# First version of a fused cross-attention plus routed two-expert FFN kernel in raw Bass, with hand-written semaphores, split-bf16 scores and token sorting by expert

A Trainium2 kernel in raw Bass, reviewed for correctness before it was run.

## The reference

~~~python
import numpy as np
import jax
import jax.numpy as jnp
def _softmax(x, axis=-1):
    return jax.nn.softmax(x, axis=axis)
def _gelu(x):
    return jax.nn.gelu(x, approximate=True)
def _silu(x):
    return jax.nn.silu(x)
def _sigmoid(x):
    return jax.nn.sigmoid(x)
def _layernorm(x, axis=-1, eps=1e-05):
    m = jnp.mean(x, axis=axis, keepdims=True)
    v = jnp.var(x, axis=axis, keepdims=True)
    return (x - m) / jnp.sqrt(v + eps)
def _scatter_add(tgt, idx, src, axis=0):
    return tgt.at[idx].add(src)
def _segment_sum(src, seg, n):
    return jax.ops.segment_sum(src, seg, n)
kernel_name = 'mk_xattn_ffn_d1_seqx_r4_1576ee'
def setup_inputs(seed: int=0):
    np.random.seed(seed)
    _w = jnp.asarray
    def _rec_inputs():
        import jax
        import jax.numpy as jnp
        _rk = jax.random.key(seed)
        x = 7.22e-05 + 1 * jax.random.normal(jax.random.fold_in(_rk, 1), (32, 128, 512), jnp.float32)
        _lenS = 128 - jax.random.randint(jax.random.fold_in(_rk, 7), (32,), 0, max(1, 128 // 4) + 1, jnp.int32)
        _lenS2 = 128 - jax.random.randint(jax.random.fold_in(_rk, 8), (32,), 0, max(1, 128 // 4) + 1, jnp.int32)
        _ctx_2048P = jax.random.normal(jax.random.fold_in(_rk, 11), (32, 16, 512), jnp.float32)
        _ctx_2048c = jax.random.dirichlet(jax.random.fold_in(_rk, 511), 0.3 * jnp.ones((16,), jnp.float32), (32, 128))
        _ctx_2048t = jnp.einsum('bsk,bkd->bsd', _ctx_2048c, _ctx_2048P)
        _ctx_2048t = _ctx_2048t * jax.lax.rsqrt(jnp.mean(jnp.square(_ctx_2048t)) + 1e-12) * 0.953939
        ctx_2048 = 4.13588e-05 + 0.999923 * (_ctx_2048t + 0.3 * jax.random.normal(jax.random.fold_in(_rk, 611), (32, 128, 512), jnp.float32))
        return (x, ctx_2048)
    x, ctx_2048 = _rec_inputs()
    def _L0_xattn_setup():
        import jax, jax.numpy as jnp
        import numpy as np
        N_HEAD = 8
        key = jax.random.key(seed)
        k1, k2, k3 = jax.random.split(key, 3)
        b, d, m = (4, 256, 512)
        c, n = (256, 512)
        q = jax.random.normal(k1, (b, d, m), dtype=jnp.float32)
        k = jax.random.normal(k2, (d // d * b, d, n), dtype=jnp.float32).reshape(b, d, n)
        v = jax.random.normal(k3, (b, c, n), dtype=jnp.float32)
        return {'q': q, 'k': k, 'v': v}
    _L0_xattn_all = _L0_xattn_setup()
    _L0_xattn_in = {k: v for k, v in _L0_xattn_all.items() if k in ()}
    del _L0_xattn_all
    def _L0_ffn_setup():
        import jax, jax.numpy as jnp
        import numpy as np
        DIM = 512
        HIDDEN = 2048
        NUM_EXPERTS = 2
        BATCH, SEQ = (4, 256)
        key = jax.random.key(seed)
        k1, k2, k3, k4 = jax.random.split(key, 4)
        x = jax.random.normal(k1, (BATCH, SEQ, DIM), dtype=jnp.float32)
        w_router = jax.random.normal(k2, (NUM_EXPERTS, DIM), dtype=jnp.float32) * (1.0 / np.sqrt(DIM))
        w_fc = jax.random.normal(k3, (NUM_EXPERTS, HIDDEN, DIM), dtype=jnp.float32) * (1.0 / np.sqrt(DIM))
        w_proj = jax.random.normal(k4, (NUM_EXPERTS, DIM, HIDDEN), dtype=jnp.float32) * (1.0 / np.sqrt(HIDDEN))
        return {'x': x, 'w_router': w_router, 'w_fc': w_fc, 'w_proj': w_proj}
    _L0_ffn_all = _L0_ffn_setup()
    _L0_ffn_in = {k: v for k, v in _L0_ffn_all.items() if k in ('w_router', 'w_fc', 'w_proj')}
    del _L0_ffn_all
    return {'x': x, 'ctx_2048': ctx_2048, 'L0_ffn_w_router': _L0_ffn_in['w_router'], 'L0_ffn_w_fc': _L0_ffn_in['w_fc'], 'L0_ffn_w_proj': _L0_ffn_in['w_proj']}
def reference(x, ctx_2048, L0_ffn_w_router, L0_ffn_w_fc, L0_ffn_w_proj):
    import jax
    import jax.numpy as jnp
    def _L0_xattn_ref(q, k, v):
        import jax, jax.numpy as jnp
        import numpy as np
        N_HEAD = 8
        b, d, m = q.shape
        c = v.shape[1]
        h = N_HEAD
        qh = q.reshape(b * h, d // h, m)
        kh = k.reshape(b * h, d // h, -1)
        vh = v.reshape(b * h, c // h, -1)
        scale = 1.0 / jnp.sqrt(jnp.asarray(d // h, dtype=q.dtype))
        qk = jnp.einsum('bdm,bdn->bmn', qh, kh) * scale
        sm = jax.nn.softmax(qk, axis=-1)
        ret = jnp.einsum('bmn,bcn->bcm', sm, vh)
        return ret.reshape(b, c, m)
    def _L0_ffn_ref(x, w_router, w_fc, w_proj):
        import jax, jax.numpy as jnp
        import numpy as np
        DIM = 512
        HIDDEN = 2048
        NUM_EXPERTS = 2
        BATCH, SEQ = (4, 256)
        bsz, seq, dim = x.shape
        num_experts = w_router.shape[0]
        x_flat = x.reshape(-1, dim)
        logits = x_flat @ w_router.T
        probs = jax.nn.softmax(logits, axis=-1)
        top_idx = jnp.argmax(probs, axis=-1)
        top_weight = jnp.take_along_axis(probs, top_idx[:, None], axis=1)[:, 0]
        h = jnp.einsum('nd,ehd->enh', x_flat, w_fc)
        a = jnp.square(jnp.where(h >= 0, h, 0.5 * h))
        expert_out = jnp.einsum('enh,edh->end', a, w_proj)
        mask = (top_idx[None, :] == jnp.arange(num_experts)[:, None]).astype(x.dtype)
        out = jnp.einsum('end,en->nd', expert_out, mask * top_weight[None, :])
        return out.reshape(bsz, seq, dim)
    x = x + _L0_xattn_ref(_layernorm(x, axis=-1), ctx_2048, ctx_2048)
    x = x + _L0_ffn_ref(_layernorm(x, axis=-1), L0_ffn_w_router, L0_ffn_w_fc, L0_ffn_w_proj)
    return x
_drawn_inputs = setup_inputs
def setup_inputs(seed=0):
    import zlib
    import numpy as np
    out = dict(_drawn_inputs(seed))
    spreads = {}
    factors = {}
    for name, (base, spread) in spreads.items():
        noise = np.random.default_rng([zlib.crc32(name.encode()), seed]).standard_normal(out[name].shape)
        drawn = base * np.exp(spread * noise) if base else spread * noise
        out[name] = jnp.asarray(drawn.astype(out[name].dtype))
    for name, factor in factors.items():
        out[name] = (out[name] * factor).astype(out[name].dtype)
    return out
~~~

## The kernel

A first version; none has passed the check yet.

The kernel runs both residual layers in one program on five hand-synchronised engines. Attention is software-pipelined over 32 batches. Scores use a three-way bf16 split stacked along the contraction, and the row maximum is folded in as two extra contraction rows. Each batch's second layernorm statistics, router difference and token number travel with the row into a DRAM buffer sorted by expert. A second phase then runs one expert per 128-row tile and scatters the result back. Weight transposes are hidden inside the attention loop, and the second phase reuses the first phase's SBUF.

~~~python
from contextlib import ExitStack
import concourse.bass as bass
from concourse import mybir
ALU = mybir.AluOpType
ACT = mybir.ActivationFunctionType
AX = mybir.AxisListType
F32 = mybir.dt.float32
BF16 = mybir.dt.bfloat16
I32 = mybir.dt.int32
P = 128
def wait(eng, sem, value):
    if not isinstance(value, int) or value > 0:
        eng.wait_ge(sem, value)
def build_program(nc, x, ctx, w_router, w_fc, w_proj, out):
    NB, D, M = x.shape
    H = 8
    DH = D // H
    NCH = M // P
    GH = 4
    NG = H // GH
    NQ = NG * NCH
    NE, HID, _ = w_fc.shape
    NTOK = NB * D
    CAP = NTOK + P
    NT = CAP // P
    KC = M // P
    HS = HID // 512
    ROW = M + 4
    LEAD = 3
    SPLIT = 6
    KR = SPLIT * DH
    EPS = 1e-5
    SCALE = 1.0 / float(DH) ** 0.5
    RING = 3
    K_PART = [0, 1, 0, 1, 2, 0]
    Q_PART = [0, 0, 1, 1, 0, 2]
    assert D == P and M == 512 and NQ == H and NB == NE * HID // P
    sorted_rows = nc.dram_tensor("sorted_rows", (CAP, ROW), F32, kind="Internal").ap()
    wproj_t = nc.dram_tensor("wproj_t", (P, NE, HID // P, M), F32, kind="Internal").ap()
    x_dh = x.rearrange("b (h d) m -> b d h m", d=DH)
    ctx_dh = ctx.rearrange("b (h d) m -> b d h m", d=DH)
    wfc_rows = w_fc.rearrange("e (r p) d -> (e r) p d", p=P)
    wpr_rows = w_proj.rearrange("e (r p) n -> (e r) p n", p=P)
    def wfc_block(n):
        return wfc_rows[n]
    def wpr_block(n):
        return wpr_rows[n // 4, :, bass.ds((n % 4) * 512, 512)]
    with ExitStack() as outer:
        def sem(name):
            return outer.enter_context(nc.semaphore(name))
        def psum(name, shape):
            return outer.enter_context(nc.psum_tensor(name, shape, F32))
        def keep(name, shape, dt):
            return outer.enter_context(nc.sbuf_tensor(name, shape, dt))
        bank = [psum(f"bank{i}", [P, 512]) for i in range(8)]
        s_bank, st_bank, o_bank, m_bank = bank[0:2], bank[2:4], bank[4:6], bank[6:8]
        ident = keep("ident", [P, P], F32)
        left_mark = keep("left_mark", [P, 1], F32)
        left_mark2 = keep("left_mark2", [P, 1], F32)
        neghalf = keep("neghalf", [P, 1], F32)
        expert_of = keep("expert_of", [1, NT], I32)
        wfc_sb = keep("wfc_sb", [P, NE, KC, HID], F32)
        inner = ExitStack()
        def sb(name, shape, dt):
            return inner.enter_context(nc.sbuf_tensor(name, shape, dt))
        kst = sb("kst", [P, RING, H, M], BF16)
        qst = sb("qst", [P, RING, H, M], BF16)
        probs = sb("probs", [P, 4, GH, M], F32)
        x_in = sb("x_in", [P, M], F32)
        c_in = sb("c_in", [P, M], F32)
        x_res = sb("x_res", [P, M], F32)
        kparts = sb("kparts", [P, 3, M], BF16)
        qparts = sb("qparts", [P, 3, M], BF16)
        krest = sb("krest", [P, M], F32)
        qrest = sb("qrest", [P, M], F32)
        qf = sb("qf", [P, M], F32)
        vt = sb("vt", [P, H, NCH, 2 * DH], F32)
        vt_next = sb("vt_next", [P, RING, H, NCH, DH], F32)
        max_head = sb("max_head", [P, LEAD * NCH], F32)
        maxes = sb("maxes", [P, H * NCH], F32)
        cparts = sb("cparts", [H * NCH, 2, P], BF16)
        crest = sb("crest", [H * NCH, P], F32)
        o_sb = sb("o_sb", [P, NG, M], F32)
        o_norm = sb("o_norm", [P, NCH, D], F32)
        rsum = sb("rsum", [P, NCH, GH], F32)
        row = sb("row", [P, ROW], F32)
        xln = sb("xln", [P, M], F32)
        prod = sb("prod", [P, M], F32)
        wr = sb("wr", [P, NE, M], F32)
        wdiff = sb("wdiff", [P, M], F32)
        stats1 = sb("stats1", [P, 6], F32)
        mv1 = sb("mv1", [P, 2], F32)
        ve1 = sb("ve1", [P, 1], F32)
        rstd1 = sb("rstd1", [P, 1], F32)
        stats2 = sb("stats2", [P, 6], F32)
        mv2 = sb("mv2", [P, 2], F32)
        ve2 = sb("ve2", [P, 1], F32)
        rstd2 = sb("rstd2", [P, 1], F32)
        ldiff = sb("ldiff", [P, 1], F32)
        to_one = sb("to_one", [P, 1], BF16)
        upper = sb("upper", [P, P], BF16)
        ones = sb("ones", [P, P], BF16)
        count1 = sb("count1", [P, 1], F32)
        ident_i = sb("ident_i", [P, 1], I32)
        token = sb("token", [P, 1], F32)
        neg_a = sb("neg_a", [P, 1], F32)
        neg_b = sb("neg_b", [P, 1], F32)
        slot = sb("slot", [P, 1], I32)
        pad_row = sb("pad_row", [P, ROW], F32)
        pad_slot = sb("pad_slot", [P, 1], I32)
        pad_f = sb("pad_f", [P, 1], F32)
        starts_i = sb("starts_i", [1, NT], I32)
        starts = sb("starts", [1, NT], F32)
        wst = [sb("wst0", [P, 512], F32), sb("wst1", [P, 512], F32)]
        wpr_out = sb("wpr_out", [P, NCH, P], F32)
        inner.close()
        second = outer.enter_context(ExitStack())
        def sb2(name, shape, dt):
            return second.enter_context(nc.sbuf_tensor(name, shape, dt))
        wpr_sb = sb2("wpr_sb", [P, NE, HID // P, M], F32)
        rows_in = sb2("rows_in", [P, 2, ROW], F32)
        f_ln = sb2("f_ln", [P, M], F32)
        f_lnt = sb2("f_lnt", [P, KC, P], F32)
        half_h = sb2("half_h", [P, 2, 512], F32)
        leaky = sb2("leaky", [P, 2, 512], F32)
        act = sb2("act", [P, 2, 512], F32)
        act_t = sb2("act_t", [P, HID // P, P], F32)
        absd = sb2("absd", [P, 1], F32)
        negd = sb2("negd", [P, 1], F32)
        expd = sb2("expd", [P, 1], F32)
        den = sb2("den", [P, 1], F32)
        top_w = sb2("top_w", [P, 1], F32)
        y_out = sb2("y_out", [P, M], F32)
        y_token = sb2("y_token", [P, 1], I32)
        h_bank, at_bank, y_bank, xt_bank = bank[0:2], bank[2:4], bank[4], bank[5]
        x_loaded, c_loaded, res_loaded = sem("x_loaded"), sem("c_loaded"), sem("res_loaded")
        wr_loaded = sem("wr_loaded")
        wst_loaded = [sem("wst_loaded0"), sem("wst_loaded1")]
        const_a, const_ready = sem("const_a"), sem("const_ready")
        v_const = sem("v_const")
        wdiff_ready = sem("wdiff_ready")
        k1_done, krest_done, k2_done, k3_done = (sem(n) for n in ("k1_done", "krest_done", "k2_done", "k3_done"))
        q1_done, qrest_done, q2_done, q3_done = (sem(n) for n in ("q1_done", "qrest_done", "q2_done", "q3_done"))
        stats1_done, mv1_done, ve1_done, rstd1_done, q_done = (
            sem(n) for n in ("stats1_done", "mv1_done", "ve1_done", "rstd1_done", "q_done"))
        k_stacked, q_stacked = sem("k_stacked"), sem("q_stacked")
        scored, maxed, head_copied = sem("scored"), sem("maxed"), sem("head_copied")
        max_t, c1_done, crest_done, c2_done, c_stacked = (
            sem(n) for n in ("max_t", "c1_done", "crest_done", "c2_done", "c_stacked"))
        shifted, exped, pv_done = sem("shifted"), sem("exped"), sem("pv_done")
        v_t, v_moved, v_half = sem("v_t"), sem("v_moved"), [sem("v_half0"), sem("v_half1")]
        o_moved = [sem("o_moved0"), sem("o_moved1")]
        o_t = [sem("o_t0"), sem("o_t1")]
        rsum_done = [sem("rsum_done0"), sem("rsum_done1")]
        o_normed = [sem("o_normed0"), sem("o_normed1")]
        o_back, mid_done = sem("o_back"), sem("mid_done")
        stats2_done, mv2_done, ve2_done, rstd2_done = (
            sem(n) for n in ("stats2_done", "mv2_done", "ve2_done", "rstd2_done"))
        xln_done, ldiff_done, one_done, ranked, nega_done, negb_done = (
            sem(n) for n in ("xln_done", "ldiff_done", "one_done", "ranked", "nega_done", "negb_done"))
        slot_done, count_done, token_done, row_done, scattered = (
            sem(n) for n in ("slot_done", "count_done", "token_done", "row_done", "scattered"))
        pad_a, pad_done, table_a, table_done, padded = (
            sem(n) for n in ("pad_a", "pad_done", "table_a", "table_done", "padded"))
        w_t = [sem("w_t0"), sem("w_t1")]
        w_moved = [sem("w_moved0"), sem("w_moved1")]
        wpr_stored = sem("wpr_stored")
        wpr_loaded, rows_loaded = sem("wpr_loaded"), sem("rows_loaded")
        f_ln_done, f_t, f_t_moved = sem("f_ln_done"), sem("f_t"), sem("f_t_moved")
        h_done, half_done, leaky_done, act_done, a_t, a_t_moved = (
            sem(n) for n in ("h_done", "half_done", "leaky_done", "act_done", "a_t", "a_t_moved"))
        negd_done, absd_done, expd_done, den_done, top_done = (
            sem(n) for n in ("negd_done", "absd_done", "expd_done", "den_done", "top_done"))
        y_psum, y_done, y_stored = sem("y_psum"), sem("y_done"), sem("y_stored")
        y_summed, count_init, passed = sem("y_summed"), sem("count_init"), sem("passed")
        scalar_left, vector_left = sem("scalar_left"), sem("vector_left")
        def has(b):
            return not isinstance(b, int) or 0 <= b < NB
        def iterations(eng, emit):
            for it in range(-3, 1):
                emit(it)
            with eng.Fori(1, NB - 4) as it:
                emit(it)
            for it in range(NB - 4, NB + 1):
                emit(it)
        def tiles(eng, emit):
            emit(0)
            with eng.Fori(1, NT) as i:
                emit(i)
        def score_head(it, s):
            return (it + 1, s + LEAD) if s < H - LEAD else (it + 2, s + LEAD - H)
        def settled(eng):
            eng.sem_inc(passed, 1)
        block = outer.enter_context(nc.Block())
        @block.sync
        def _(sp):
            sp.dma_start(wr[:, :, :], w_router.partition_broadcast(P)).then_inc(wr_loaded, 16)
            def load_inputs(b):
                wait(sp, krest_done, b)
                wait(sp, k1_done, b)
                wait(sp, v_t, b)
                sp.dma_start(c_in[:, :], ctx_dh[b]).then_inc(c_loaded, 16)
                wait(sp, q_done, b)
                sp.dma_start(x_in[:, :], x_dh[b]).then_inc(x_loaded, 16)
            load_inputs(0)
            for kind, block_of in ((0, wfc_block), (1, wpr_block)):
                sp.dma_start(wst[kind][:, :], block_of(0)).then_inc(wst_loaded[kind], 16)
            def step(it):
                if has(it + 2):
                    b = it + 2
                    wait(sp, shifted, (b - RING + 1) * NQ * GH)
                    settled(sp)
                    wait(sp, k3_done, b + 1)
                    for n, part in enumerate(K_PART):
                        if part == 0:
                            wait(sp, k1_done, b + 1)
                        if part == 1:
                            wait(sp, k2_done, b + 1)
                        sp.dma_start(kst[n * DH:(n + 1) * DH, b % RING, :, :],
                                     kparts[:, part, :]).then_inc(k_stacked, 16)
                if has(it - 1):
                    wait(sp, mid_done, it - 1)
                    sp.dma_start(x_res[:, :], x[it - 1]).then_inc(res_loaded, 16)
                if has(it + 2):
                    wait(sp, q1_done, b + 1)
                    wait(sp, q2_done, b + 1)
                    wait(sp, q3_done, b + 1)
                    settled(sp)
                    for n, part in enumerate(Q_PART):
                        sp.dma_start(qst[n * DH:(n + 1) * DH, b % RING, :, :],
                                     qparts[:, part, :]).then_inc(q_stacked, 16)
                if has(it) and has(it + 1):
                    sp.wait_ge(w_t[0], it + 1)
                    sp.dma_start(wst[0][:, :], wfc_block(it + 1)).then_inc(wst_loaded[0], 16)
                if has(it):
                    sp.wait_ge(w_moved[1], it + 1)
                    e, r, s = it // 16, (it // 4) % 4, it % 4
                    sp.dma_start(wproj_t[:, e, bass.ds(s * 4, 4), bass.ds(r * P, P)],
                                 wpr_out[:, :, :]).then_inc(wpr_stored, 16)
                    if has(it + 1):
                        sp.wait_ge(w_t[1], it + 1)
                        sp.dma_start(wst[1][:, :], wpr_block(it + 1)).then_inc(wst_loaded[1], 16)
                if has(it + 1):
                    b = it + 1
                    for n, made in ((0, c1_done), (1, c2_done)):
                        sp.wait_ge(made, b + 1)
                        sp.dma_start(qst[KR + n:KR + n + 1, b % RING, :, :],
                                     cparts[:, n, :]).then_inc(c_stacked, 16)
                if has(it + 4):
                    load_inputs(it + 4)
            iterations(sp, step)
            sp.wait_ge(scalar_left, 1)
            sp.wait_ge(vector_left, 1)
            sp.wait_ge(wpr_stored, 16 * NB)
            sp.wait_ge(scattered, 16 * NB)
            sp.wait_ge(padded, 16)
            sp.dma_start(rows_in[:, 0, :], sorted_rows[0:P, :]).then_inc(rows_loaded, 16)
            sp.wait_ge(rows_loaded, 16)
            sp.dma_start(rows_in[:, 1, :], sorted_rows[P:2 * P, :]).then_inc(rows_loaded, 16)
            for e in range(NE):
                for s in range(4):
                    sp.dma_start(wpr_sb[:, e, 4 * s:4 * s + 4, :],
                                 wproj_t[:, e, 4 * s:4 * s + 4, :]).then_inc(wpr_loaded, 16)
            with sp.Fori(2, NT) as i:
                sp.wait_ge(y_done, i - 1)
                sp.wait_ge(rows_loaded, 16 * i)
                sp.dma_start(rows_in[:, i % 2, :], sorted_rows[bass.ds(i * P, P), :]).then_inc(rows_loaded, 16)
        @block.gpsimd
        def _(pool):
            pool.memset(ident[:, :], 0.0).then_inc(const_a, 1)
            pool.memset(upper[:, :], 1.0).then_inc(const_a, 1)
            pool.memset(ones[:, :], 1.0).then_inc(const_ready, 1)
            pool.memset(neghalf[:, :], -0.5).then_inc(const_ready, 1)
            pool.wait_ge(const_a, 2)
            pool.affine_select(out=ident[:, :], in_=ident[:, :], compare_op=ALU.not_equal, fill=1.0, base=0,
                               pattern=[[-1, P]], channel_multiplier=1).then_inc(const_ready, 1)
            pool.affine_select(out=upper[:, :], in_=upper[:, :], compare_op=ALU.is_gt, fill=0.0, base=0,
                               pattern=[[1, P]], channel_multiplier=-1).then_inc(const_ready, 1)
            pool.iota(ident_i[:, :], pattern=[[0, 1]], base=0, channel_multiplier=1).then_inc(const_ready, 1)
            pool.iota(starts_i[:, :], pattern=[[P, NT]], base=0, channel_multiplier=0).then_inc(const_ready, 1)
            pool.wait_ge(const_ready, 6)
            def power(dst, var, tmp, have, mid, done, b):
                pool.wait_ge(have, b + 1)
                settled(pool)
                pool.tensor_scalar(tmp[:, :], var, EPS, None, ALU.add).then_inc(mid, 1)
                pool.wait_ge(mid, b + 1)
                pool.tensor_tensor(dst[:, :], tmp[:, :], neghalf[:, :], ALU.pow).then_inc(done, 1)
            def values(b, g):
                wait(pool, pv_done, NQ * (b - 1) + NCH * (g + 1))
                pool.wait_ge(v_moved, b + 1)
                pool.tensor_copy(vt[:, g * GH:(g + 1) * GH, :, 0:DH],
                                 vt_next[:, b % RING, g * GH:(g + 1) * GH, :, :]).then_inc(v_half[g], 1)
            def step(it):
                if has(it):
                    values(it, 1)
                if has(it + 3):
                    b = it + 3
                    pool.wait_ge(k1_done, b + 1)
                    wait(pool, k2_done, b)
                    pool.tensor_tensor(krest[:, :], c_in[:, :], kparts[:, 0, :], ALU.subtract).then_inc(krest_done, 1)
                    power(rstd1, mv1[:, 1:2], ve1, mv1_done, ve1_done, rstd1_done, b)
                    pool.wait_ge(k2_done, b + 1)
                    pool.wait_ge(krest_done, b + 1)
                    pool.tensor_tensor(kparts[:, 2, :], krest[:, :], kparts[:, 1, :], ALU.subtract).then_inc(k3_done, 1)
                if has(it + 1):
                    values(it + 1, 0)
                if has(it - 1):
                    power(rstd2, mv2[:, 1:2], ve2, mv2_done, ve2_done, rstd2_done, it - 1)
                if has(it + 3):
                    pool.wait_ge(q1_done, b + 1)
                    wait(pool, q2_done, b)
                    pool.tensor_tensor(qrest[:, :], qf[:, :], qparts[:, 0, :], ALU.subtract).then_inc(qrest_done, 1)
                    pool.wait_ge(q2_done, b + 1)
                    pool.wait_ge(qrest_done, b + 1)
                    pool.tensor_tensor(qparts[:, 2, :], qrest[:, :], qparts[:, 1, :], ALU.subtract).then_inc(q3_done, 1)
                if has(it - 1):
                    pool.wait_ge(slot_done, it)
                    pool.wait_ge(row_done, it)
                    settled(pool)
                    pool.indirect_dma_start(
                        out=sorted_rows[:, :], out_offset=bass.IndirectOffsetOnAxis(ap=slot[:, 0:1], axis=0),
                        in_=row[:, :], in_offset=None).then_inc(scattered, 16)
            iterations(pool, step)
            pool.wait_ge(pad_done, 1)
            pool.indirect_dma_start(
                out=sorted_rows[:, :], out_offset=bass.IndirectOffsetOnAxis(ap=pad_slot[:, 0:1], axis=0),
                in_=pad_row[:, :], in_offset=None).then_inc(padded, 16)
            with pool.Fori(0, NT) as i:
                pool.wait_ge(y_done, i + 1)
                settled(pool)
                pool.indirect_dma_start(
                    out=out[:, :], out_offset=bass.IndirectOffsetOnAxis(ap=y_token[:, 0:1], axis=0),
                    in_=y_out[:, :], in_offset=None, bounds_check=NTOK - 1, oob_is_err=False).then_inc(y_stored, 16)
            pool.wait_ge(y_stored, 16 * NT)
        @block.scalar
        def _(sc):
            def exps(b, q):
                for hh in range(GH):
                    n = (b * NQ + q) * GH + hh
                    sc.wait_ge(shifted, n + 1)
                    if hh == 0:
                        wait(sc, pv_done, b * NQ + q - 3)
                    nc.scalar.activation(probs[:, q % 4, hh, :], st_bank[hh % 2][:, :], ACT.Exp,
                                         scale=SCALE).then_inc(exped, 1)
            def step(it):
                for s in range(NQ):
                    if s == 0 and has(it - 1):
                        o_evac(it - 1, 1)
                    if s < NQ - 1 and has(it):
                        exps(it, s + 1)
                    if s == NQ - 1 and has(it + 1):
                        exps(it + 1, 0)
                    b = it + 3
                    if s == 0 and has(it):
                        sc.wait_ge(w_t[0], it + 1)
                        nc.scalar.activation(wfc_sb[:, it // 16, :, bass.ds((it % 16) * P, P)],
                                             m_bank[0][:, :].rearrange("p (k n) -> p k n", k=KC),
                                             ACT.Copy).then_inc(w_moved[0], 1)
                    if s == 2 and has(b):
                        sc.wait_ge(c_loaded, 16 * (b + 1))
                        wait(sc, k_stacked, 16 * SPLIT * b)
                        nc.scalar.activation(kparts[:, 0, :], c_in[:, :], ACT.Copy).then_inc(k1_done, 1)
                    if s == 3 and has(b):
                        sc.wait_ge(q_done, b + 1)
                        wait(sc, q_stacked, 16 * SPLIT * b)
                        nc.scalar.activation(qparts[:, 0, :], qf[:, :], ACT.Copy).then_inc(q1_done, 1)
                    if s == 4 and has(b):
                        sc.wait_ge(krest_done, b + 1)
                        nc.scalar.activation(kparts[:, 1, :], krest[:, :], ACT.Copy).then_inc(k2_done, 1)
                    if s == 4 and has(it):
                        sc.wait_ge(w_t[1], it + 1)
                        wait(sc, wpr_stored, 16 * it)
                        nc.scalar.activation(wpr_out[:, :, :],
                                             m_bank[0][:, :].rearrange("p (k n) -> p k n", k=NCH),
                                             ACT.Copy).then_inc(w_moved[1], 1)
                    if s == 4 and has(it):
                        o_evac(it, 0)
                    if s == 6 and has(b):
                        sc.wait_ge(qrest_done, b + 1)
                        nc.scalar.activation(qparts[:, 1, :], qrest[:, :], ACT.Copy).then_inc(q2_done, 1)
                    if s == 6 and has(b):
                        sc.wait_ge(v_t, b + 1)
                        wait(sc, v_half[1], b - RING + 1)
                        nc.scalar.activation(
                            vt_next[:, b % RING, :, :, :].rearrange("p h c d -> p c h d"),
                            m_bank[0][:, :].rearrange("p (c d h) -> p c h d", c=NCH, h=H),
                            ACT.Copy).then_inc(v_moved, 1)
            def o_evac(b, g):
                sc.wait_ge(pv_done, NQ * b + NCH * (g + 1))
                wait(sc, o_t[g], b)
                nc.scalar.activation(o_sb[:, g, :], o_bank[g][:, :], ACT.Copy).then_inc(o_moved[g], 1)
            iterations(sc, step)
            nc.scalar.activation(left_mark[:, :], neghalf[:, :], ACT.Copy).then_inc(scalar_left, 1)
            sc.wait_ge(vector_left, 1)
            def tile(i):
                sc.wait_ge(absd_done, i + 1)
                nc.scalar.activation(expd[:, :], absd[:, :], ACT.Exp, scale=-1.0).then_inc(expd_done, 1)
                for hs in range(HS):
                    n = i * HS + hs
                    sc.wait_ge(h_done, n + 1)
                    nc.scalar.activation(half_h[:, hs % 2, :], h_bank[hs % 2][:, :], ACT.Copy,
                                         scale=0.5).then_inc(half_done, 1)
                    sc.wait_ge(leaky_done, n + 1)
                    wait(sc, a_t, n - 1)
                    nc.scalar.activation(act[:, hs % 2, :], leaky[:, hs % 2, :], ACT.Square).then_inc(act_done, 1)
            tiles(sc, tile)
        @block.tensor
        def _(pe):
            pe.wait_ge(const_ready, 6)
            pe.wait_ge(v_const, 2)
            def transposed(b, src, dst, done):
                for k in range(NCH):
                    last = nc.tensor.transpose(dst[:, k * P:(k + 1) * P], src[:, k * P:(k + 1) * P], ident[:, :])
                last.then_inc(done, 1)
            def score(b, h, j):
                n = (b * H + h) * NCH + j
                if h == 0 and j == 0:
                    pe.wait_ge(k_stacked, 16 * SPLIT * (b + 1))
                    pe.wait_ge(q_stacked, 16 * SPLIT * (b + 1))
                wait(pe, maxed, n - 1)
                nc.tensor.matmul(s_bank[j % 2][:, :], qst[0:KR, b % RING, h, j * P:(j + 1) * P],
                                 kst[0:KR, b % RING, h, :], start=True, stop=True).then_inc(scored, 1)
            def shift(b, q, hh):
                n = (b * NQ + q) * GH + hh
                h, c = (q // NCH) * GH + hh, q % NCH
                if q == 0 and hh == 0:
                    pe.wait_ge(c_stacked, 32 * (b + 1))
                wait(pe, exped, n - 1)
                nc.tensor.matmul(st_bank[hh % 2][:, :], kst[0:KR + 2, b % RING, h, c * P:(c + 1) * P],
                                 qst[0:KR + 2, b % RING, h, :], start=True, stop=True).then_inc(shifted, 1)
            def product(b, q):
                g, c = q // NCH, q % NCH
                pe.wait_ge(exped, (b * NQ + q + 1) * GH)
                if c == 0:
                    pe.wait_ge(v_half[g], b + 1)
                    wait(pe, o_moved[g], b)
                for hh in range(GH):
                    last = nc.tensor.matmul(o_bank[g][32 * hh:32 * hh + 32, :], vt[:, g * GH + hh, c, :],
                                            probs[:, q % 4, hh, :], start=(c == 0), stop=(c == NCH - 1))
                last.then_inc(pv_done, 1)
            def made(n):
                return min(n, NB) if isinstance(n, int) else n
            def step(it):
                for s in range(NQ):
                    sb_, sh = score_head(it, s)
                    tb, tq = (it, s + 1) if s < NQ - 1 else (it + 1, 0)
                    for j in range(NCH):
                        if has(tb):
                            shift(tb, tq, j)
                        if has(sb_):
                            score(sb_, sh, j)
                    if has(it):
                        product(it, s)
                    if s == 0 and has(it):
                        pe.wait_ge(wst_loaded[0], 16 * (it + 1))
                        wait(pe, v_moved, made(it + 3))
                        wait(pe, count_done, it - 1)
                        transposed(it, wst[0], m_bank[0], w_t[0])
                    if s == 1 and has(it - 1):
                        pe.wait_ge(o_moved[1], it)
                        pe.wait_ge(o_normed[0], it)
                        transposed(it - 1, o_sb[:, 1, :], m_bank[1], o_t[1])
                    if s == 3 and has(it - 1):
                        pe.wait_ge(o_normed[1], it)
                        for k in range(NCH):
                            last = nc.tensor.transpose(m_bank[1][:, k * P:(k + 1) * P], o_norm[:, k, :], ident[:, :])
                        last.then_inc(o_back, 1)
                    if s == 4 and has(it):
                        pe.wait_ge(wst_loaded[1], 16 * (it + 1))
                        pe.wait_ge(w_moved[0], it + 1)
                        transposed(it, wst[1], m_bank[0], w_t[1])
                    if s == 5 and has(it):
                        pe.wait_ge(o_moved[0], it + 1)
                        wait(pe, mid_done, it)
                        transposed(it, o_sb[:, 0, :], m_bank[1], o_t[0])
                    if s == 5 and has(it + 1):
                        pe.wait_ge(maxed, (it + 2) * H * NCH)
                        pe.wait_ge(head_copied, it + 2)
                        wait(pe, w_moved[1], it + 1)
                        wait(pe, v_moved, made(it + 3))
                        wait(pe, count_done, it - 1)
                        nc.tensor.transpose(m_bank[0][0:H * NCH, 0:P], maxes[:, :], ident[:, :]).then_inc(max_t, 1)
                    if s == 6 and has(it + 3):
                        pe.wait_ge(c_loaded, 16 * (it + 4))
                        wait(pe, crest_done, it + 2)
                        wait(pe, v_moved, it + 3)
                        transposed(it + 3, c_in, m_bank[0], v_t)
                    if s == 7 and has(it - 1):
                        pe.wait_ge(one_done, it)
                        wait(pe, w_moved[1], made(it + 1))
                        wait(pe, crest_done, made(it + 2))
                        wait(pe, v_moved, made(it + 4))
                        nc.tensor.matmul(m_bank[0][:, 0:1], upper[:, :], to_one[:, :], start=True, stop=True)
                        nc.tensor.matmul(m_bank[0][:, 1:2], ones[:, :], to_one[:, :], start=True,
                                         stop=True).then_inc(ranked, 1)
            iterations(pe, step)
            pe.wait_ge(scalar_left, 1)
            pe.wait_ge(vector_left, 1)
            pe.wait_ge(table_done, 1)
            def flip(i):
                pe.wait_ge(f_ln_done, i + 1)
                wait(pe, f_t_moved, i)
                transposed(i, f_ln, xt_bank, f_t)
            def tile(i, more=True):
                e = pe.value_load(expert_of[0:1, bass.ds(i, 1)], min_val=0, max_val=NE - 1)
                def up(hs):
                    n = i * HS + hs
                    wait(pe, leaky_done, n - 1)
                    for k in range(KC):
                        last = nc.tensor.matmul(h_bank[hs % 2][:, :], f_lnt[:, k, :],
                                                wfc_sb[:, e, k, hs * 512:(hs + 1) * 512],
                                                start=(k == 0), stop=(k == KC - 1))
                    last.then_inc(h_done, 1)
                def turn(hs):
                    n = i * HS + hs
                    pe.wait_ge(act_done, n + 1)
                    wait(pe, a_t_moved, n - 1)
                    transposed(i, act[:, hs % 2, :], at_bank[hs % 2], a_t)
                def down(hs):
                    pe.wait_ge(a_t_moved, i * HS + hs + 1)
                    if hs == 0:
                        wait(pe, y_done, i)
                    for k in range(4 * hs, 4 * hs + 4):
                        last = nc.tensor.matmul(y_bank[:, :], act_t[:, k, :], wpr_sb[:, e, k, :],
                                                start=(k == 0), stop=(k == HID // P - 1))
                    if hs == HS - 1:
                        last.then_inc(y_psum, 1)
                pe.wait_ge(f_t_moved, i + 1)
                up(0)
                up(1)
                turn(0)
                up(2)
                turn(1)
                up(3)
                turn(2)
                if isinstance(i, int) and i == 0:
                    pe.wait_ge(wpr_loaded, 16 * 4 * NE)
                down(0)
                turn(3)
                down(1)
                if more:
                    flip(i + 1)
                down(2)
                down(3)
            flip(0)
            tile(0)
            with pe.Fori(1, NT - 1) as i:
                tile(i)
            tile(NT - 1, more=False)
        @block.vector
        def _(dve):
            nc.vector.memset(kst[KR:KR + 2, :, :, :], 1.0).then_inc(v_const, 1)
            nc.vector.memset(vt[:, :, :, DH:2 * DH], 1.0).then_inc(v_const, 1)
            nc.vector.memset(count1[:, :], 0.0).then_inc(count_init, 1)
            nc.vector.memset(pad_row[:, :], 0.0).then_inc(pad_a, 1)
            dve.wait_ge(const_ready, 6)
            nc.vector.tensor_copy(token[:, :], ident_i[:, :]).then_inc(count_init, 1)
            nc.vector.tensor_copy(starts[:, :], starts_i[:, :]).then_inc(table_a, 1)
            dve.wait_ge(wr_loaded, 16)
            nc.vector.tensor_tensor(wdiff[:, :], wr[:, 1, :], wr[:, 0, :], ALU.subtract).then_inc(wdiff_ready, 1)
            dve.wait_ge(count_init, 2)
            dve.wait_ge(wdiff_ready, 1)
            def norm(b, g):
                dve.wait_ge(o_t[g], b + 1)
                got = m_bank[1][:, :].rearrange("p (j h r) -> p j h r", j=NCH, h=GH)
                nc.vector.reciprocal(rsum[:, :, :], got[:, :, :, DH]).then_inc(rsum_done[g], 1)
                dve.wait_ge(rsum_done[g], b + 1)
                nc.vector.tensor_tensor(
                    o_norm[:, :, g * GH * DH:(g + 1) * GH * DH].rearrange("p j (h r) -> p j h r", h=GH),
                    got[:, :, :, 0:DH], rsum[:, :, :].unsqueeze(3).to_broadcast([P, NCH, GH, DH]),
                    ALU.mult).then_inc(o_normed[g], 1)
            def maxima(b, h):
                for j in range(NCH):
                    dve.wait_ge(scored, (b * H + h) * NCH + j + 1)
                    dst = max_head if h < LEAD else maxes
                    nc.vector.reduce_max(dst[:, h * NCH + j:h * NCH + j + 1], s_bank[j % 2][:, :],
                                         AX.X).then_inc(maxed, 1)
            def step(it):
                for s in range(NQ):
                    if s == 0 and has(it + 1):
                        wait(dve, max_t, it + 1)
                        dve.wait_ge(maxed, (it + 1) * H * NCH + LEAD * NCH)
                        nc.vector.tensor_copy(maxes[:, 0:LEAD * NCH], max_head[:, :]).then_inc(head_copied, 1)
                        dve.wait_ge(head_copied, it + 2)
                    b, h = score_head(it, s)
                    if has(b):
                        maxima(b, h)
                    if s == 1 and has(it - 1):
                        norm(it - 1, 1)
                    if s == 2 and has(it + 3):
                        b = it + 3
                        dve.wait_ge(x_loaded, 16 * (b + 1))
                        nc.vector.bn_stats(stats1[:, :], x_in[:, :]).then_inc(stats1_done, 1)
                        dve.wait_ge(stats1_done, b + 1)
                        wait(dve, ve1_done, b)
                        settled(dve)
                        nc.vector.bn_aggr(mv1[:, :], stats1[:, :]).then_inc(mv1_done, 1)
                    if s == 3 and has(it + 3):
                        b = it + 3
                        dve.wait_ge(rstd1_done, b + 1)
                        wait(dve, q1_done, b)
                        wait(dve, qrest_done, b)
                        nc.vector.tensor_scalar(qf[:, :], x_in[:, :], mv1[:, 0:1], rstd1[:, 0:1], ALU.subtract,
                                                ALU.mult).then_inc(q_done, 1)
                    if s == 3 and has(it - 1):
                        middle(it - 1)
                    if s == 4 and has(it - 1):
                        route(it - 1)
                    if s == 5 and has(it):
                        norm(it, 0)
                    if s == 5 and has(it + 1):
                        shifts(it + 1)
                    if s == 7 and has(it - 1):
                        place(it - 1)
            def middle(b):
                dve.wait_ge(o_back, b + 1)
                dve.wait_ge(res_loaded, 16 * (b + 1))
                wait(dve, scattered, 16 * b)
                nc.vector.tensor_tensor(row[:, 0:M], m_bank[1][:, :], x_res[:, :], ALU.add).then_inc(mid_done, 1)
                dve.wait_ge(mid_done, b + 1)
                nc.vector.bn_stats(stats2[:, :], row[:, 0:M]).then_inc(stats2_done, 1)
                dve.wait_ge(stats2_done, b + 1)
                settled(dve)
                nc.vector.bn_aggr(row[:, M:M + 2], stats2[:, :]).then_inc(mv2_done, 1)
            def route(b):
                dve.wait_ge(rstd2_done, b + 1)
                nc.vector.tensor_scalar(xln[:, :], row[:, 0:M], row[:, M:M + 1], row[:, M + 1:M + 2], ALU.subtract,
                                        ALU.mult).then_inc(xln_done, 1)
                dve.wait_ge(xln_done, b + 1)
                nc.vector.tensor_tensor_reduce(out=prod[:, :], in0=xln[:, :], in1=wdiff[:, :], scale=1.0,
                                               scalar=0.0, op0=ALU.mult, op1=ALU.add,
                                               accum_out=row[:, M + 2:M + 3]).then_inc(ldiff_done, 1)
                dve.wait_ge(ldiff_done, b + 1)
                wait(dve, ranked, b)
                nc.vector.tensor_scalar(to_one[:, :], row[:, M + 2:M + 3], 0.0, None, ALU.is_gt).then_inc(one_done, 1)
            def shifts(b):
                dve.wait_ge(max_t, b + 1)
                wait(dve, c_stacked, 32 * b)
                top = m_bank[0][0:H * NCH, 0:P]
                nc.vector.tensor_scalar(cparts[:, 0, :], top, -1.0, None, ALU.mult).then_inc(c1_done, 1)
                dve.wait_ge(c1_done, b + 1)
                nc.vector.scalar_tensor_tensor(out=crest[:, :], in0=top, scalar=-1.0, in1=cparts[:, 0, :],
                                               op0=ALU.mult, op1=ALU.subtract).then_inc(crest_done, 1)
                dve.wait_ge(crest_done, b + 1)
                nc.vector.tensor_copy(cparts[:, 1, :], crest[:, :]).then_inc(c2_done, 1)
            def place(b):
                dve.wait_ge(ranked, b + 1)
                wait(dve, token_done, b)
                wait(dve, count_done, b)
                nc.vector.scalar_tensor_tensor(out=neg_a[:, :], in0=m_bank[0][:, 0:1], scalar=count1[:, 0:1],
                                               in1=token[:, :], op0=ALU.add, op1=ALU.subtract).then_inc(nega_done, 1)
                nc.vector.scalar_tensor_tensor(out=neg_b[:, :], in0=token[:, :], scalar=float(CAP - 1),
                                               in1=to_one[:, :], op0=ALU.subtract, op1=ALU.mult).then_inc(negb_done, 1)
                dve.wait_ge(nega_done, b + 1)
                dve.wait_ge(negb_done, b + 1)
                nc.vector.scalar_tensor_tensor(out=slot[:, :], in0=neg_a[:, :], scalar=-1.0, in1=neg_b[:, :],
                                               op0=ALU.mult, op1=ALU.subtract).then_inc(slot_done, 1)
                nc.vector.tensor_copy(row[:, M + 3:M + 4].bitcast(I32), token[:, :]).then_inc(row_done, 1)
                nc.vector.tensor_scalar(token[:, :], token[:, :], float(P), None, ALU.add).then_inc(token_done, 1)
                nc.vector.tensor_tensor(count1[:, :], count1[:, :], m_bank[0][:, 1:2], ALU.add).then_inc(count_done, 1)
            iterations(dve, step)
            dve.wait_ge(pad_a, 1)
            dve.wait_ge(count_done, NB)
            nc.vector.memset(pad_row[:, M + 3:M + 4].bitcast(I32), NTOK).then_inc(pad_a, 1)
            nc.vector.tensor_scalar(pad_f[:, :], count1[:, :], -1.0, float(NTOK), ALU.mult, ALU.add).then_inc(pad_a, 1)
            dve.wait_ge(pad_a, 3)
            nc.vector.tensor_tensor(pad_slot[:, :], pad_f[:, :], ident_i[:, :], ALU.add).then_inc(pad_done, 1)
            dve.wait_ge(table_a, 1)
            nc.vector.tensor_scalar(expert_of[:, :], starts[:, :], pad_f[0:1, 0:1], None, ALU.is_gt).then_inc(table_done, 1)
            dve.wait_ge(padded, 16)
            nc.vector.tensor_copy(left_mark2[:, :], neghalf[:, :]).then_inc(vector_left, 1)
            dve.wait_ge(scalar_left, 1)
            def normalise(i):
                dve.wait_ge(rows_loaded, 16 * (i + 1))
                wait(dve, f_t, i)
                nc.vector.tensor_scalar(f_ln[:, :], rows_in[:, i % 2, 0:M], rows_in[:, i % 2, M:M + 1],
                                        rows_in[:, i % 2, M + 1:M + 2], ALU.subtract,
                                        ALU.mult).then_inc(f_ln_done, 1)
                wait(dve, absd_done, i)
                nc.vector.tensor_scalar(negd[:, :], rows_in[:, i % 2, M + 2:M + 3], -1.0, None,
                                        ALU.mult).then_inc(negd_done, 1)
                dve.wait_ge(negd_done, i + 1)
                wait(dve, expd_done, i)
                nc.vector.tensor_tensor(absd[:, :], rows_in[:, i % 2, M + 2:M + 3], negd[:, :],
                                        ALU.max).then_inc(absd_done, 1)
            def take(i):
                dve.wait_ge(f_t, i + 1)
                wait(dve, h_done, HS * i)
                nc.vector.tensor_copy(f_lnt[:, :, :], xt_bank[:, :].rearrange("p (k n) -> p k n", k=KC)).then_inc(f_t_moved, 1)
            def tile(i, more=True):
                def leak(hs):
                    n = i * HS + hs
                    dve.wait_ge(half_done, n + 1)
                    wait(dve, act_done, n - 1)
                    nc.vector.tensor_tensor(leaky[:, hs % 2, :], h_bank[hs % 2][:, :], half_h[:, hs % 2, :],
                                            ALU.max).then_inc(leaky_done, 1)
                def turned(hs):
                    dve.wait_ge(a_t, i * HS + hs + 1)
                    wait(dve, y_psum, i)
                    nc.vector.tensor_copy(act_t[:, 4 * hs:4 * hs + 4, :],
                                          at_bank[hs % 2][:, :].rearrange("p (k n) -> p k n", k=4)).then_inc(a_t_moved, 1)
                dve.wait_ge(expd_done, i + 1)
                nc.vector.tensor_scalar(den[:, :], expd[:, :], 1.0, None, ALU.add).then_inc(den_done, 1)
                dve.wait_ge(den_done, i + 1)
                nc.vector.reciprocal(top_w[:, :], den[:, :]).then_inc(top_done, 1)
                leak(0)
                leak(1)
                turned(0)
                leak(2)
                turned(1)
                leak(3)
                turned(2)
                if more:
                    normalise(i + 1)
                turned(3)
                if more:
                    take(i + 1)
                dve.wait_ge(y_psum, i + 1)
                dve.wait_ge(top_done, i + 1)
                wait(dve, y_stored, 16 * i)
                nc.vector.scalar_tensor_tensor(out=y_out[:, :], in0=y_bank[:, :], scalar=top_w[:, 0:1],
                                               in1=rows_in[:, i % 2, 0:M], op0=ALU.mult,
                                               op1=ALU.add).then_inc(y_summed, 1)
                nc.vector.tensor_copy(y_token[:, :], rows_in[:, i % 2, M + 3:M + 4].bitcast(I32)).then_inc(y_done, 1)
            normalise(0)
            take(0)
            tile(0)
            with dve.Fori(1, NT - 1) as i:
                tile(i)
            tile(NT - 1, more=False)
_INS = ["x", "ctx_2048", "L0_ffn_w_router", "L0_ffn_w_fc", "L0_ffn_w_proj"]
def kernel(**inputs):
    import concourse.bacc as bacc
    import numpy as np
    from concourse import mybir as _mybir
    from concourse.bass_utils import run_bass_kernel_spmd
    nc = bacc.Bacc("TRN2", target_bir_lowering=False, num_devices=1)
    arrays, args = {}, []
    for name in _INS:
        a = np.ascontiguousarray(inputs[name])
        arrays[f"in_{name}"] = a
        args.append(nc.dram_tensor(f"in_{name}", a.shape, _mybir.dt.from_np(a.dtype), kind="ExternalInput").ap())
    batches, rows, feats = inputs["x"].shape
    out = nc.dram_tensor("out", (batches * rows, feats), _mybir.dt.float32, kind="ExternalOutput").ap()
    build_program(nc, *args, out)
    r = run_bass_kernel_spmd(nc, [arrays], core_ids=[0])
    return r.results[0]["out"].reshape(batches, rows, feats)
~~~

## The check

The check is the build for the chip, then a run in the instruction-level simulator with its race detector on. The run must end, and the outputs must be finite and agree with the reference within bounds. The ways it can end:

A. it passes
B. a data race: two accesses to the same memory (SBUF, PSUM or DRAM) that nothing orders, a PSUM bank conflict among them
C. a semaphore race: a wait that different increments can meet, or an increment or clear that is not ordered with a wait and can change what the wait sees
D. deadlock or hang: instructions wait on each other for ever, whether the build finds the cycle, the simulator stops, or the run times out
E. NaN or inf turns up in an output or on the way
F. wrong values: finite, but they differ from the reference by more than the check allows
G. a read of memory that was never written or still holds another tile's data, or an access out of bounds
H. the build refuses the kernel: no space, an operand or instruction that the hardware rules do not allow, or a check of the builder such as low-precision accumulation
I. the chip stops the program with an error

## The review, before the run

Least trusted place: the second layernorm's statistics, which pass between VectorE and GpSimd.

**Second layernorm.** `middle` ends with `nc.vector.bn_aggr(row[:, M:M + 2], stats2[:, :]).then_inc(mv2_done, 1)`, so mean and variance land in columns 512 and 513 of `row`. GpSimd then runs `power(rstd2, mv2[:, 1:2], ve2, mv2_done, ve2_done, rstd2_done, it - 1)`.
- `mv2` is allocated by `sb("mv2", [P, 2], F32)`, and no instruction writes it. Its bytes belong to no earlier tensor.
- The semaphore order is sound, but it guards a different buffer from the one read. The first execution is at `it = 1`, on never-written memory, which the simulator fills with NaN. If the read is tolerated, `ve2` and `rstd2` become NaN.
- `rstd2` has no reader. `route` multiplies by `row[:, M + 1:M + 2]`, and `normalise` by `rows_in[:, i % 2, M + 1:M + 2]`. Both hold the variance, where rstd is needed.
- If the read is tolerated, the FFN input is off by a factor var^1.5, and its squared activation by var^3. Routing sign survives because the variance is positive.

**PSUM.**
- `s_bank`: `wait(pe, maxed, n - 1)` frees the bank used two scores ago. The order of n is monotonic through `score_head`. Safe.
- `st_bank` waits on `exped` in the same way. `probs` has four slots and `pv_done >= 8b+q-3`. Safe.
- `o_bank`: four heads write four quadrants, each with its own start, and `o_moved[g] >= b` precedes reuse. Safe.
- `m_bank[0]`: the wfc, wpr, max, value and rank uses are chained by `w_moved`, `crest_done`, `v_moved` and `count_done`. `made` caps the tail trips at 32. Safe.
- `m_bank[1]`: `o_normed`, `o_back` and `mid_done` serialise its three uses. Safe.

**SBUF reuse.**
- The `kst`/`qst` ring of 3 waits for `shifted >= 32(b-2)` before slot `b % 3` is refilled. Safe.
- `c_in` waits for `krest_done`, `k1_done` and `v_t`, which are all its readers. `x_in` waits for `q_done`. Safe.
- `vt_next` is released by `v_half[1]`; group 0 is copied earlier in Pool order. Safe.
- `maxes` is guarded by `max_t` and `head_copied`. Safe.
- Phase change: SP waits for `scalar_left`, `vector_left`, `wpr_stored`, `scattered` and `padded`. The second phase's buffers end near byte 96,300 of the shared area, short of `row` at about 118,000. Safe.

**Semaphores.**
- `const_ready` gets exactly 6 increments, `k_stacked` and `q_stacked` 96 per batch, `c_stacked` 32, and `wpr_loaded` 128 in all.
- The next batch's stack DMAs cannot start until the previous 96 have arrived, because the `kparts` and `qparts` rewrites wait on them.
- `passed` has no waiter.
- Tracing trips -3 to 1, 28 to 32 and the tile loop found no cycle. Pool's `power` for batch `it-1` needs only `middle`, which needs PE's `o_back` at `s == 3`.

**Space, indices and layout.**
- The first phase needs about 206 KB per partition against about 213 KB usable, by the Trainium skill's SBUF page.
- Stacked rows are `d*8+h`, which agrees with the `(c d h)` view of the values.
- Slots are `token - rank` for expert 0 and `CAP-1-rank` for expert 1. The 128 pad rows keep every tile to one expert.
- Pad tokens hold 4096 and are dropped by `bounds_check=NTOK - 1`.

**Residual build risk.** Some DMAs have equal element counts but different shapes, for example `[128, 512]` from `[16, 8, 512]`. There is also `% 3` on loop values, and `ALU.pow` on GpSimd.

The orderings hold wherever they were traced. The read of `mv2` is certain on every batch. What remains open is whether it is reported as a never-written read, as a NaN on the way, or only as wrong final values.

A 0.01, B 0.06, C 0.03, D 0.04, E 0.25, F 0.13, G 0.42, H 0.05, I 0.01

Forecast: G

## The result

The version read memory that it had not written, or went out of bounds.

~~~text
RuntimeError: Attempt to read data for sbuf tensor mv2 (id: 42) accessed memory that's uninitialized
~~~

## The repair

A later version passed the same check. Against the failing version:

~~~diff
--- before.py
+++ after.py
@@ -93,10 +93,7 @@
         ve1 = sb("ve1", [P, 1], F32)
         rstd1 = sb("rstd1", [P, 1], F32)
         stats2 = sb("stats2", [P, 6], F32)
-        mv2 = sb("mv2", [P, 2], F32)
         ve2 = sb("ve2", [P, 1], F32)
-        rstd2 = sb("rstd2", [P, 1], F32)
-        ldiff = sb("ldiff", [P, 1], F32)
         to_one = sb("to_one", [P, 1], BF16)
         upper = sb("upper", [P, P], BF16)
         ones = sb("ones", [P, P], BF16)
@@ -263,7 +260,9 @@
                                  wproj_t[:, e, 4 * s:4 * s + 4, :]).then_inc(wpr_loaded, 16)
             with sp.Fori(2, NT) as i:
                 sp.wait_ge(y_done, i - 1)
+                settled(sp)
                 sp.wait_ge(rows_loaded, 16 * i)
+                settled(sp)
                 sp.dma_start(rows_in[:, i % 2, :], sorted_rows[bass.ds(i * P, P), :]).then_inc(rows_loaded, 16)
         @block.gpsimd
         def _(pool):
@@ -284,7 +283,7 @@
                 settled(pool)
                 pool.tensor_scalar(tmp[:, :], var, EPS, None, ALU.add).then_inc(mid, 1)
                 pool.wait_ge(mid, b + 1)
-                pool.tensor_tensor(dst[:, :], tmp[:, :], neghalf[:, :], ALU.pow).then_inc(done, 1)
+                pool.tensor_tensor(dst, tmp[:, :], neghalf[:, :], ALU.pow).then_inc(done, 1)
             def values(b, g):
                 wait(pool, pv_done, NQ * (b - 1) + NCH * (g + 1))
                 pool.wait_ge(v_moved, b + 1)
@@ -298,14 +297,14 @@
                     pool.wait_ge(k1_done, b + 1)
                     wait(pool, k2_done, b)
                     pool.tensor_tensor(krest[:, :], c_in[:, :], kparts[:, 0, :], ALU.subtract).then_inc(krest_done, 1)
-                    power(rstd1, mv1[:, 1:2], ve1, mv1_done, ve1_done, rstd1_done, b)
+                    power(rstd1[:, :], mv1[:, 1:2], ve1, mv1_done, ve1_done, rstd1_done, b)
                     pool.wait_ge(k2_done, b + 1)
                     pool.wait_ge(krest_done, b + 1)
                     pool.tensor_tensor(kparts[:, 2, :], krest[:, :], kparts[:, 1, :], ALU.subtract).then_inc(k3_done, 1)
                 if has(it + 1):
                     values(it + 1, 0)
                 if has(it - 1):
-                    power(rstd2, mv2[:, 1:2], ve2, mv2_done, ve2_done, rstd2_done, it - 1)
+                    power(row[:, M + 1:M + 2], row[:, M + 1:M + 2], ve2, mv2_done, ve2_done, rstd2_done, it - 1)
                 if has(it + 3):
                     pool.wait_ge(q1_done, b + 1)
                     wait(pool, q2_done, b)
~~~

## Which parts matter

Each of these was run through the same check:

- only the part of the repair at lines 266 to 267 (from `sp.wait_ge(rows_loaded, 16 * i)`) of the failing version: read memory that it had not written, or went out of bounds, as before
- only the part of the repair at lines 301 to 301 (from `power(rstd1, mv1[:, 1:2], ve1, mv1_done, ve1_done, rstd1_done, b)`) of the failing version: read memory that it had not written, or went out of bounds, as before
- only the part of the repair at lines 308 to 308 (from `power(rstd2, mv2[:, 1:2], ve2, mv2_done, ve2_done, rstd2_done, it - 1)`) of the failing version: passed the check

## Why

**The fault.** `middle` puts the second layernorm's mean and variance into the row itself: `nc.vector.bn_aggr(row[:, M:M + 2], stats2[:, :]).then_inc(mv2_done, 1)`. GpSimd then takes the variance from elsewhere: `power(rstd2, mv2[:, 1:2], ve2, mv2_done, ve2_done, rstd2_done, it - 1)`. The tensor `mv2` appears only in its allocation, `mv2 = sb("mv2", [P, 2], F32)`, and in that call. Nothing writes it.

The semaphores do not help. `mv2_done` rises when `row` has been written, so the wait in `power` is met correctly and then releases a read of a different buffer.

**How the message comes about.** The call is guarded by `has(it - 1)`. Trips -3, -2, -1 and 0 give -4 to -1, so all four skip it. The loop `eng.Fori(1, NB - 4)` comes next, and there `has` is true for a loop value. On its first trip, with `it` equal to 1 and batch 0, Pool waits for `mv2_done` to reach 1. It then issues `pool.tensor_scalar(tmp[:, :], var, EPS, None, ALU.add)` with `var` as `mv2[:, 1:2]`. This is the only read of `mv2` in the program, and the message names that tensor: "sbuf tensor mv2 (id: 42) accessed memory that's uninitialized".

**A second half of the same mistake.** The result goes to `rstd2`, which nothing reads. `route` and `normalise` scale by column `M + 1` of the row, where the variance still stands.

**The repair.** The line that matters is `power(row[:, M + 1:M + 2], row[:, M + 1:M + 2], ve2, mv2_done, ve2_done, rstd2_done, it - 1)`. It reads the variance where `bn_aggr` put it and writes the reciprocal deviation back into the column that `route` and `normalise` read. The write in place is safe: the column is first copied with epsilon into `ve2`, and the power waits on `ve2_done`. `route` waits on `rstd2_done`. Run alone, this line passed the check, so it is a cure and not merely a silencing of the check.

**What has nothing to do with it.**
- The added `settled(sp)` calls in the second phase, run alone, failed as before.
- Passing `rstd1[:, :]` at the first call, run alone, failed as before.
- Changing `dst[:, :]` to `dst` was not run alone. It was not needed, since line 308 passed without it.
- Deleting `mv2`, `rstd2` and `ldiff` is tidying. The passing run of line 308 alone still allocated them.

**Not settled.** A change that only initialised `mv2` would presumably remove the message and leave the variance as the scale. Whether the value comparison would then fail was not run. The message does not name the instruction; that rests on there being a single reader.

## On a chip

By the code, a chip would give wrong results, although nothing shown ran on one. The stale content of `mv2` would end in `rstd2`, which has no reader, so the harm would come from the variance left in column `M + 1` of `row`, which would scale the FFN input in place of the reciprocal deviation.

## The review in hindsight

The review named the fault and the right letter. The deciding step was to pair the producer with the consumer by buffer and not by semaphore: "The semaphore order is sound, but it guards a different buffer from the one read." It also found that `rstd2` has no reader and that both layernorm uses take the variance, which is why line 308 had to change its destination as well as its source.

One flaw lies in the spread of chances. The read was called "certain on every batch", yet a NaN outcome kept 0.25 and wrong values 0.13. The review's own finding that `rstd2` has no reader showed that a NaN from `mv2` could not reach an output, which left only a NaN on the way, in `ve2` and `rstd2`. The read itself also comes before any value made from it, and it is where the simulator stopped.

## What to carry to other kernels

For each semaphore wait that guards a read of new data, check that the buffer the waiter reads was written by the increment's instruction or by one ordered before it; a matching name such as `mv2_done` proves nothing. When a value is moved from its own tensor into a column of a larger one, follow every producer and consumer, and list the tensors left with no writer or no reader. An on-chip tensor with a reader that runs and no writer, under its own name or through another tensor on the same bytes, is an uninitialised read, and a result with no reader often means that its intended consumer is using something else.
